# Moving two depthwise-conv accumulators into PSUM and forming the softplus step on the vector engine alone, with its semaphores merged

A Trainium2 kernel in raw Bass, reviewed for correctness before it was run.

## The reference

~~~python
import numpy as np
import jax
import jax.numpy as jnp
def _softmax(x, axis=-1):
    return jax.nn.softmax(x, axis=axis)
def _gelu(x):
    return jax.nn.gelu(x, approximate=True)
def _silu(x):
    return jax.nn.silu(x)
def _sigmoid(x):
    return jax.nn.sigmoid(x)
def _layernorm(x, axis=-1, eps=1e-05):
    m = jnp.mean(x, axis=axis, keepdims=True)
    v = jnp.var(x, axis=axis, keepdims=True)
    return (x - m) / jnp.sqrt(v + eps)
def _scatter_add(tgt, idx, src, axis=0):
    return tgt.at[idx].add(src)
def _segment_sum(src, seg, n):
    return jax.ops.segment_sum(src, seg, n)
kernel_name = 'mk_metaformer_d1_conv_nhwc768_r2_e43b19'
def setup_inputs(seed: int=0):
    np.random.seed(seed)
    _w = jnp.asarray
    def _rec_inputs():
        import jax
        import jax.numpy as jnp
        _gk = jax.random.key(seed)
        x = -0.0004039 + 1 * jax.random.normal(jax.random.fold_in(_gk, 1), (4, 32, 32, 384), jnp.float32)
        return x
    x = _rec_inputs()
    def _L0_conv_setup():
        import jax, jax.numpy as jnp
        import numpy as np
        B_, H_, W_, DM = (4, 32, 32, 384)
        DI = int(0.5 * DM)
        N = 16
        R = -(-DM // 16)
        K = 4
        def selective_scan(xs, dts, As, Bs, Cs, Dsk):
            u = jnp.moveaxis(xs, -1, 0)
            d = jnp.moveaxis(dts, -1, 0)
            Bt = jnp.moveaxis(Bs, -1, 0)
            Ct = jnp.moveaxis(Cs, -1, 0)
            def step(h, inp):
                u_t, d_t, B_t, C_t = inp
                dA = jnp.exp(d_t[..., None] * As)
                h = h * dA + (d_t * u_t)[..., None] * B_t[:, :, None, :]
                y = jnp.einsum('bkcn,bkn->bkc', h, C_t)
                return (h, y)
            h0 = jnp.zeros(u.shape[1:] + (As.shape[-1],), u.dtype)
            _, ys = jax.lax.scan(step, h0, (u, d, Bt, Ct))
            ys = jnp.moveaxis(ys, 0, -1)
            return ys + Dsk[None, :, :, None] * xs
        key = jax.random.key(seed)
        ks = jax.random.split(key, 8)
        s = lambda i, shape, sc=0.02: jax.random.normal(ks[i], shape, jnp.float32) * sc
        return dict(x=jax.random.normal(ks[0], (B_, H_, W_, DM), jnp.float32), in_proj_w=s(1, (2 * DI, DM)), conv_w=s(2, (DI, 1, 3, 3)), conv_b=jnp.zeros((DI,), jnp.float32), x_proj_w=s(3, (K, R + 2 * N, DI)), dt_projs_w=s(4, (K, DI, R)), dt_projs_b=s(5, (K, DI)), A_logs=jnp.log(jnp.tile(jnp.arange(1, N + 1, dtype=jnp.float32)[None, :], (K * DI, 1))), Ds=jnp.ones((K * DI,), jnp.float32), out_norm_g=jnp.ones((DI,), jnp.float32), out_norm_b=jnp.zeros((DI,), jnp.float32), out_proj_w=s(6, (DM, DI)))
    _L0_conv_all = _L0_conv_setup()
    _L0_conv_in = {k: v for k, v in _L0_conv_all.items() if k in ('in_proj_w', 'conv_w', 'conv_b', 'x_proj_w', 'dt_projs_w', 'dt_projs_b', 'A_logs', 'Ds', 'out_norm_g', 'out_norm_b', 'out_proj_w')}
    del _L0_conv_all
    def _L0_ffn_setup():
        import jax, jax.numpy as jnp
        import numpy as np
        NUM_EXPERT = 8
        TOP_K = 1
        key = jax.random.key(seed)
        ks = jax.random.split(key, 6)
        B, S, D, E, F = (8, 1024, 384, 8, 469)
        scale = 0.02
        return {'x': jax.random.normal(ks[0], (B, S, D), dtype=jnp.float32), 'Wg': jax.random.normal(ks[1], (E, D), dtype=jnp.float32) * scale, 'bg': jnp.zeros((E,), dtype=jnp.float32), 'W1': jax.random.normal(ks[2], (E, F, D), dtype=jnp.float32) * scale, 'W2': jax.random.normal(ks[3], (E, F, D), dtype=jnp.float32) * scale, 'W3': jax.random.normal(ks[4], (E, D, F), dtype=jnp.float32) * scale}
    _L0_ffn_all = _L0_ffn_setup()
    _L0_ffn_in = {k: v for k, v in _L0_ffn_all.items() if k in ('Wg', 'bg', 'W1', 'W2', 'W3')}
    del _L0_ffn_all
    return {'x': x, 'L0_conv_in_proj_w': _L0_conv_in['in_proj_w'], 'L0_conv_conv_w': _L0_conv_in['conv_w'], 'L0_conv_conv_b': _L0_conv_in['conv_b'], 'L0_conv_x_proj_w': _L0_conv_in['x_proj_w'], 'L0_conv_dt_projs_w': _L0_conv_in['dt_projs_w'], 'L0_conv_dt_projs_b': _L0_conv_in['dt_projs_b'], 'L0_conv_A_logs': _L0_conv_in['A_logs'], 'L0_conv_Ds': _L0_conv_in['Ds'], 'L0_conv_out_norm_g': _L0_conv_in['out_norm_g'], 'L0_conv_out_norm_b': _L0_conv_in['out_norm_b'], 'L0_conv_out_proj_w': _L0_conv_in['out_proj_w'], 'L0_ffn_Wg': _L0_ffn_in['Wg'], 'L0_ffn_bg': _L0_ffn_in['bg'], 'L0_ffn_W1': _L0_ffn_in['W1'], 'L0_ffn_W2': _L0_ffn_in['W2'], 'L0_ffn_W3': _L0_ffn_in['W3']}
def reference(x, L0_conv_in_proj_w, L0_conv_conv_w, L0_conv_conv_b, L0_conv_x_proj_w, L0_conv_dt_projs_w, L0_conv_dt_projs_b, L0_conv_A_logs, L0_conv_Ds, L0_conv_out_norm_g, L0_conv_out_norm_b, L0_conv_out_proj_w, L0_ffn_Wg, L0_ffn_bg, L0_ffn_W1, L0_ffn_W2, L0_ffn_W3):
    import jax
    import jax.numpy as jnp
    def _L0_conv_ref(x, in_proj_w, conv_w, conv_b, x_proj_w, dt_projs_w, dt_projs_b, A_logs, Ds, out_norm_g, out_norm_b, out_proj_w):
        import jax, jax.numpy as jnp
        import numpy as np
        B_, H_, W_, DM = (4, 32, 32, 384)
        DI = int(0.5 * DM)
        N = 16
        R = -(-DM // 16)
        K = 4
        def selective_scan(xs, dts, As, Bs, Cs, Dsk):
            u = jnp.moveaxis(xs, -1, 0)
            d = jnp.moveaxis(dts, -1, 0)
            Bt = jnp.moveaxis(Bs, -1, 0)
            Ct = jnp.moveaxis(Cs, -1, 0)
            def step(h, inp):
                u_t, d_t, B_t, C_t = inp
                dA = jnp.exp(d_t[..., None] * As)
                h = h * dA + (d_t * u_t)[..., None] * B_t[:, :, None, :]
                y = jnp.einsum('bkcn,bkn->bkc', h, C_t)
                return (h, y)
            h0 = jnp.zeros(u.shape[1:] + (As.shape[-1],), u.dtype)
            _, ys = jax.lax.scan(step, h0, (u, d, Bt, Ct))
            ys = jnp.moveaxis(ys, 0, -1)
            return ys + Dsk[None, :, :, None] * xs
        B, H, W, _ = x.shape
        L = H * W
        xz = x @ in_proj_w.T
        xh, z = jnp.split(xz, 2, axis=-1)
        xc = jnp.transpose(xh, (0, 3, 1, 2))
        xc = jax.lax.conv_general_dilated(xc, conv_w, (1, 1), 'SAME', feature_group_count=DI)
        xc = jax.nn.silu(xc + conv_b[None, :, None, None])
        x_flat = xc.reshape(B, DI, L)
        x_t = jnp.transpose(xc, (0, 1, 3, 2)).reshape(B, DI, L)
        x_hwwh = jnp.stack([x_flat, x_t], 1)
        xs = jnp.concatenate([x_hwwh, jnp.flip(x_hwwh, -1)], 1)
        x_dbl = jnp.einsum('bkdl,kcd->bkcl', xs, x_proj_w)
        dts, Bs, Cs = jnp.split(x_dbl, [R, R + N], axis=2)
        dts = jnp.einsum('bkrl,kdr->bkdl', dts, dt_projs_w)
        dts = jax.nn.softplus(dts + dt_projs_b[None, :, :, None])
        As = -jnp.exp(A_logs).reshape(K, DI, N)
        out_y = selective_scan(xs, dts, As, Bs, Cs, Ds.reshape(K, DI))
        inv_y = jnp.flip(out_y[:, 2:4], -1)
        wh_y = jnp.transpose(out_y[:, 1].reshape(B, DI, W, H), (0, 1, 3, 2)).reshape(B, DI, L)
        invwh_y = jnp.transpose(inv_y[:, 1].reshape(B, DI, W, H), (0, 1, 3, 2)).reshape(B, DI, L)
        y = out_y[:, 0] + inv_y[:, 0] + wh_y + invwh_y
        y = jnp.transpose(y, (0, 2, 1)).reshape(B, H, W, DI)
        mu = y.mean(-1, keepdims=True)
        var = y.var(-1, keepdims=True)
        y = (y - mu) / jnp.sqrt(var + 1e-05) * out_norm_g + out_norm_b
        y = y * jax.nn.silu(z)
        return y @ out_proj_w.T
    def _L0_ffn_ref(x, Wg, bg, W1, W2, W3):
        import jax, jax.numpy as jnp
        import numpy as np
        NUM_EXPERT = 8
        TOP_K = 1
        B, S, D = x.shape
        E = Wg.shape[0]
        xf = x.reshape(B * S, D)
        gate = xf @ Wg.T + bg
        vals, idx = jax.lax.top_k(gate, TOP_K)
        probs = jax.nn.softmax(vals, axis=-1)
        dispatch = jnp.sum(jax.nn.one_hot(idx, E, dtype=x.dtype) * probs[..., None], axis=1)
        h = jax.nn.silu(jnp.einsum('td,efd->tef', xf, W1)) * jnp.einsum('td,efd->tef', xf, W2)
        out = jnp.einsum('tef,edf,te->td', h, W3, dispatch)
        return out.reshape(B, S, D)
    def _gn(v, G=32, eps=1e-05):
        B_, H_, W_, C_ = v.shape
        g = v.reshape(B_, H_, W_, G, C_ // G)
        m = jnp.mean(g, axis=(1, 2, 4), keepdims=True)
        s = jnp.var(g, axis=(1, 2, 4), keepdims=True)
        return ((g - m) / jnp.sqrt(s + eps)).reshape(v.shape)
    def _ln_c(v, eps=1e-06):
        m = jnp.mean(v, axis=-1, keepdims=True)
        s = jnp.var(v, axis=-1, keepdims=True)
        return (v - m) / jnp.sqrt(s + eps)
    def _ln_t(v, eps=1e-05):
        m = jnp.mean(v, axis=-1, keepdims=True)
        s = jnp.var(v, axis=-1, keepdims=True)
        return (v - m) / jnp.sqrt(s + eps)
    def _to_tokens(v):
        B_, H_, W_, C_ = v.shape
        return v.reshape(B_, H_ * W_, C_)
    def _from_tokens(t, like):
        return t.reshape(like.shape)
    x = x + _L0_conv_ref(_ln_c(x), L0_conv_in_proj_w, L0_conv_conv_w, L0_conv_conv_b, L0_conv_x_proj_w, L0_conv_dt_projs_w, L0_conv_dt_projs_b, L0_conv_A_logs, L0_conv_Ds, L0_conv_out_norm_g, L0_conv_out_norm_b, L0_conv_out_proj_w)
    t = _to_tokens(x)
    t = t + _L0_ffn_ref(_ln_t(t), L0_ffn_Wg, L0_ffn_bg, L0_ffn_W1, L0_ffn_W2, L0_ffn_W3)
    x = _from_tokens(t, x)
    return x
_drawn_inputs = setup_inputs
def setup_inputs(seed=0):
    import zlib
    import numpy as np
    out = dict(_drawn_inputs(seed))
    spreads = {'L0_conv_conv_b': (0.0, 0.1),
     'L0_conv_Ds': (1.0, 0.6),
     'L0_conv_out_norm_g': (1.0, 0.6),
     'L0_conv_out_norm_b': (0.0, 0.8),
     'L0_ffn_bg': (0.0, 0.469)}
    factors = {'L0_conv_conv_w': 3.58,
     'L0_conv_x_proj_w': 64.0,
     'L0_conv_dt_projs_w': 64.0,
     'L0_conv_dt_projs_b': 200.0,
     'L0_conv_A_logs': 64.0}
    for name, (base, spread) in spreads.items():
        noise = np.random.default_rng([zlib.crc32(name.encode()), seed]).standard_normal(out[name].shape)
        drawn = base * np.exp(spread * noise) if base else spread * noise
        out[name] = jnp.asarray(drawn.astype(out[name].dtype))
    for name, factor in factors.items():
        out[name] = (out[name] * factor).astype(out[name].dtype)
    return out
~~~

## The kernel before

This version passed the check below.

Parts that the change does not touch are left out, as marked.

~~~python
from contextlib import ExitStack
import concourse.bass as bass
from concourse import mybir
F32 = mybir.dt.float32
BF16 = mybir.dt.bfloat16
I32 = mybir.dt.int32
U32 = mybir.dt.uint32
ALU = mybir.AluOpType
ACT = mybir.ActivationFunctionType
AX_X = mybir.AxisListType.X
P = 128
NB, HH, WW, DM = 4, 32, 32, 384
L = HH * WW
DI, NS, R, ND = 192, 16, 24, 4
PAIRS = NB // 2
CG = 3
KC = DM // P
TT = L // P
HALF = 512
NE, F = 8, 469
FC = 4
TOK = NB * L
TILES = TOK // P
NT = TILES + NE
PW = WW + 2
IN_ARENA = 5
RING, B_RING, C_RING = 7, 4, 6
GROUPS_OF_PAIR = 4 * 2
BY_GPSIMD = (1, 4, 7, 10, 13)
KORDER = (0, 2, 1, 3)
PREP = (0, 1, 2, 3)
ROW = DM + 2
MEAN, RSTD = DM, DM + 1
MAX_LOG = 80.5
F_LAST = F - (FC - 1) * P
def build(nc, x, w_in, conv_w, conv_b, w_xd, w_dt, bias_row, a_log, d_skip, ln_g, ln_b, w_out,
          w_gate, b_gate, w1, w2, w3, sel, ident_d, half_ones, tri_d, out):
    ctx = ExitStack()
    with ctx:
        def sb(name, shape, dt=F32):
            return ctx.enter_context(nc.sbuf_tensor(name, shape, dt))
        def sem(name):
            return ctx.enter_context(nc.semaphore(name))
        def sems(*ns):
            return [sem(n) for n in ns]
        z_dram = nc.dram_tensor("z_dram", [P, CG * L], F32, kind="Internal").ap()
        bc_dram = nc.dram_tensor("bc_dram", [ND, 4 * NS, L], F32, kind="Internal").ap()
        step_dram = nc.dram_tensor("step_dram", [ND, 2, P, CG * L], F32, kind="Internal").ap()
        t_dram = nc.dram_tensor("t_dram", [TOK, ROW], F32, kind="Internal").ap()
# ... lines 50 to 66 left out
        ARENA = 51640
# ... lines 68 to 74 left out
        GL = CG * L
        g3 = lambda ap: ap.rearrange("p (j l) -> p j l", j=CG)
        xin = [carve(GL).rearrange("p (t c) -> p t c", t=TT) for _ in range(2)]
        ring_at = top[0]
# ... lines 79 to 94 left out
        A = carve(ND * CG * NS).rearrange("p (k j n) -> p k j n", k=ND, j=CG)
# ... lines 96 to 104 left out
        X3 += [xcT[:, i * CG * HALF:(i + 1) * CG * HALF].rearrange("p (j l) -> p j l", j=CG)
               for i in range(RING - IN_ARENA)]
        delta3, du3 = ([g3(t) for t in ts_] for ts_ in (delta, du))
        xc3, y3 = g3(xc), g3(y)
        yT3 = delta3[0]
        xnT = [arena[:, ring_at + b * GL:ring_at + (b + 1) * GL].rearrange("p (k l) -> p k l", k=KC)
               for b in range(2)]
        pad_at = ring_at + 2 * GL
        padf = arena[:, pad_at:pad_at + CG * PW * PW]
        pad = padf.rearrange("p (j h w) -> p j h w", j=CG, h=PW)
        acc3 = delta3[0]
        taps_at = pad_at + CG * PW * PW
        tap = [arena[:, taps_at + i * L:taps_at + (i + 1) * L] for i in range(2)]
        win = du[0][:, 0:KC * DM].rearrange("p (k m) -> p k m", k=KC)
        zs = arena[:, taps_at + 2 * L:taps_at + 2 * L + GL]
        zs3 = g3(zs)
        assert taps_at + 2 * L + GL <= bc_at + (B_RING + C_RING) * HALF
        xcT3 = g3(xcT)
        E = [arena[:, b * GL:(b + 1) * GL] for b in range(2)]
        one_e = arena[:, ring_at:ring_at + GL]
        ln_e = arena[:, ring_at + GL:ring_at + 2 * GL]
        wxd = y[:, 0:CG * ND * P].rearrange("p (k j m) -> p k j m", k=ND, j=CG)
        wdt = y[:, CG * ND * P:2 * CG * ND * P].rearrange("p (k j m) -> p k j m", k=ND, j=CG)
# ... lines 128 to 130 left out
        sq = du[1]
        sq3 = g3(sq)
        yz3 = sq3
        std = carve(L)
# ... lines 135 to 176 left out
        hid = [carve(F) for _ in range(2)]
        hidT = [carve(FC * P).rearrange("p (k m) -> p k m", k=FC) for _ in range(2)]
        yo = [carve(DM) for _ in range(2)]
        first_rows = sb("first_rows", [P, 4], U32)
        move = sb("move", [P, 4, 2], U32)
        gap = sb("gap", [P, 4])
        psum = ctx.enter_context(nc.psum_tensor("psum", [P, 8, HALF], F32))
        bank = [psum[:, i, :] for i in range(8)]
        Yps, dups, dA = psum[:, 0:CG, :], psum[:, CG:2 * CG, :], [bank[6], bank[7]]
        V3 = [psum[:, 2 + 2 * j:4 + 2 * j, :].rearrange("p h n -> p (h n)") for j in range(CG)]
        s_const, s_setup, s_vset, s_alog = sems("const_loaded", "setup_done", "dve_setup", "a_log_clamped")
        s_x = sems("x_loaded_0", "x_loaded_1")
        s_var, s_std, s_xn, s_xTps, s_xT, s_win, s_proj, s_xh, s_z, s_zst, s_pad, s_conv, s_xc, s_xcr = sems(
            "var_ready", "std_ready", "xn_ready", "xT_in_psum", "xT_ready", "win_loaded", "proj_in_psum",
            "xh_ready", "z_ready", "z_stored", "pad_cleared", "conv_done", "xc_columns_ready",
            "xc_rows_ready")
        (s_wprep, s_xdps, s_xd, s_vps, s_abs, s_e, s_ln, s_u, s_vread, s_relu, s_delta,
         s_delta_v, s_du) = sems(
            "prep_weights", "xd_in_psum", "xd_ready", "dt_in_psum", "abs_ready",
            "exp_ready", "ln_ready", "one_plus_e_ready", "dt_read", "relu_ready", "delta_of_pool_ready",
            "delta_of_dve_ready", "du_ready")
        s_bcst = [sem(f"bc_stored_{k}") for k in range(ND)]
        s_b = [sem(f"b_loaded_{u}") for u in range(B_RING)]
        s_c = [sem(f"c_loaded_{u}") for u in range(C_RING)]
        s_dst = sems("delta_stored_0", "delta_stored_1")
        s_dust = sems("du_stored_0", "du_stored_1")
        s_steps = sems("step_loaded_0", "step_loaded_1")
        s_dups, s_dA, s_dbv, s_dbp, s_scan, s_state, s_hc, s_xfree, s_yev, s_skipw = sems(
            "du_in_psum", "dA_ready", "input_of_dve", "input_of_pool", "scan_done", "state_kept", "hc_ready",
            "x_slot_free", "y_taken", "skip_weights")
        s_mean, s_yc, s_sq, s_var2, s_std2, s_yn, s_yg, s_zld, s_yz, s_yzp = sems(
            "mean_in_psum", "yc_ready", "sq_ready", "var_in_psum",
            "std2_ready", "yn_ready", "yg_ready", "z_loaded", "yz_ready", "yz_of_pool_ready")
        s_xr = sems("x_again_0", "x_again_1")
        s_ops, s_t, s_tv, s_ts, s_cols, s_tn, s_tTps, s_tT, s_gps, s_gate, s_tst = sems(
            "out_in_psum", "t_ready", "t_var_ready", "t_std_ready", "row_columns", "tn_ready",
            "tnT_in_psum", "tnT_ready", "gate_in_psum", "gate_ready", "t_stored")
        s_prod, s_taps, s_vch, s_ach, s_iota = sems(
            "tap_product", "taps_summed", "dve_chain", "act_chain", "iotas_ready")
        s_wl, s_hot, s_cum, s_slot, s_tile, s_num, s_sorted, s_first = sems(
            "expert_weights", "hot_ready", "counts_in_psum", "slots_ready", "tile_of_token", "numbers_ready",
            "order_in_psum", "first_rows_ready")
        s_xs = [sem(f"xs_loaded_{i}") for i in range(4)]
        s_yst = sems("y_tile_stored_0", "y_tile_stored_1")
        s_gap, s_xnn, s_eTps, s_eT, s_h, s_sil, s_hid, s_hTps, s_hT, s_yps, s_yo = sems(
            "gap_written", "tile_normed", "xsT_in_psum", "xsT_ready", "hidden_in_psum", "silu_ready", "hidden_ready",
            "hiddenT_in_psum", "hiddenT_ready", "y_tile_in_psum", "y_tile_ready")
        N_CONST = 13
        BY_POOL = CG - 1
        ORDER = (0, BY_POOL, 1)
        GROUPS = 2 * TT // 4
        STEPS = ND * 2 * NS
        def place(s):
            kk, first = s // (2 * NS), (s // NS) % 2 == 0
            return kk, s // NS, int(first == (KORDER[kk] >= 2)), s % NS, first
        def inputs_before(c, by_pool):
            of_pool = c // NS * len(BY_GPSIMD) + sum(n < c % NS for n in BY_GPSIMD)
            return of_pool if by_pool else c - of_pool
        def states_before(c):
            return c // (2 * NS) * NS + min(c % (2 * NS), NS)
        block = ctx.enter_context(nc.Block())
        @block.sync
        def _(sp):
# ... lines 240 to 246 left out
            sp.dma_start(win, w_in).then_inc(s_win, 16)
            for dst, src in ((mean_w[:, :], half_ones), (tri[:, :], tri_d), (A, a_log),
                             (cw, conv_w), (cb, conv_b), (brow, bias_row), (dsk, d_skip), (lng, ln_g),
                             (lnb, ln_b), (wout, w_out), (wg[:, :, :], w_gate),
                             (bg[:, :], b_gate.partition_broadcast(P))):
                sp.dma_start(dst, src).then_inc(s_const, 16)
            for p in range(PAIRS):
                if p:
                    sp.wait_ge(s_ops, 16 * p)
                sp.dma_start(wxd, w_xd).then_inc(s_wprep, 16)
                sp.dma_start(wdt[0:64], w_dt).then_inc(s_wprep, 16)
                sp.wait_ge(s_z, 6 * (p + 1))
                if p:
                    sp.wait_ge(s_zld, 16 * p)
                    sp.wait_ge(s_tst, 16 * 2 * GROUPS)
                sp.dma_start(z_dram, zs).then_inc(s_zst, 16)
                def store_steps(i):
                    if i < ND - 1:
                        sp.wait_ge(s_delta, CG * ((ND - 1) * p + i + 1))
                    else:
                        sp.wait_ge(s_delta_v, CG * (p + 1))
                    sp.dma_start(step_dram[i, 0], delta[i % 2]).then_inc(s_dst[i % 2], 16)
                    sp.wait_ge(s_du, CG * (ND * p + i + 1))
                    sp.dma_start(step_dram[i, 1], du[i % 2]).then_inc(s_dust[i % 2], 16)
                def load_steps(g):
                    kk, _, half, _, _ = place(g * NS)
                    count = 16 * (2 * p + kk // 2 + 1)
                    sp.wait_ge(s_dst[kk % 2], count)
                    sp.wait_ge(s_dust[kk % 2], count)
                    for q in range(2):
                        src = g3(step_dram[kk, q])[:, :, half * HALF:(half + 1) * HALF]
                        sp.dma_start(steps[g % 2][q], src).then_inc(s_steps[g % 2], 16)
                def load_rows(s, to, row, loaded):
# ... lines 280 to 283 left out
                def load_b(s):
                    c = STEPS * p + s
                    if s >= B_RING:
                        by_pool = (s - B_RING) % NS in BY_GPSIMD
                        sp.wait_ge(s_dbp if by_pool else s_dbv, inputs_before(c - B_RING + 1, by_pool))
                    load_rows(s, Bs[c % B_RING], 0, s_b[c % B_RING])
                def load_c(s):
# ... lines 291 to 294 left out
                for i in range(ND):
                    sp.wait_ge(s_xd, 2 * (ND * p + i + 1))
                    sp.dma_start(bc_dram[PREP[i]], xd[i % 2][64:128, :]).then_inc(s_bcst[i], 16)
                    if i:
# ... lines 299 to 348 left out
        def _(g):
# ... lines 350 to 354 left out
            for p in range(PAIRS):
# ... lines 356 to 358 left out
                for t in range(1, 9):
                    g.wait_ge(s_prod, 9 * p + t + 1)
                    if t > 1:
                        g.wait_ge(s_taps, 8 * p + t - 1)
                    g.tensor_tensor(acc3[:, BY_POOL, :], acc3[:, BY_POOL, :], tap[t % 2], ALU.add).then_inc(s_taps, 1)
                for i, kk in enumerate(PREP):
                    if i >= 2:
                        g.wait_ge(s_dust[i % 2], 16 * (2 * p + 1))
                    for j in range(CG):
                        n, d = CG * (ND * p + i) + j + 1, delta3[i % 2][:, j, :]
                        if i < ND - 1:
                            done = CG * ((ND - 1) * p + i) + j + 1
                            g.wait_ge(s_relu, n)
                            g.wait_ge(s_ln, n)
                            g.tensor_tensor(d, d, g3(ln_e)[:, j, :], ALU.add).then_inc(s_delta, 1)
                            g.wait_ge(s_delta, done)
                        else:
                            g.wait_ge(s_delta_v, CG * p + j + 1)
                        g.tensor_tensor(du3[i % 2][:, j, :], d, (xc3 if kk < 2 else xcT3)[:, j, :], ALU.mult)\
                         .then_inc(s_du, 1)
                def input_of(s):
                    _, gr, _, n, _ = place(s)
                    c = STEPS * p + s
                    g.wait_ge(s_steps[gr % 2], 32 * (GROUPS_OF_PAIR // 2 * p + gr // 2 + 1))
                    g.wait_ge(s_b[c % B_RING], 32 * (c // B_RING + 1))
                    if c >= RING:
                        g.wait_ge(s_xfree, c - RING + 1)
# ... lines 386 to 402 left out
                for h in range(2):
                    cs = slice(h * HALF, (h + 1) * HALF)
                    g.wait_ge(s_yg, 2 * CG * p + CG * h + 1)
                    for b in range(2):
                        src = slice(64 * b, 64 * b + 64)
                        ins = g.tensor_tensor(yz3[0:64, b, cs], y3[src, 0, cs], g3(z2)[src, 0, cs], ALU.mult)
                    ins.then_inc(s_yzp, 1)
            g.wait_ge(s_ops, 16 * PAIRS)
# ... lines 411 to 442 left out
        def _(a):
# ... lines 444 to 452 left out
            for p in range(PAIRS):
# ... lines 454 to 463 left out
                def xh_out(q):
                    j, h = ORDER[q // 2], q % 2
                    a.wait_ge(s_proj, p * 12 + q + 1)
                    a.activation(pad[:, j, 1 + 16 * h:17 + 16 * h, 1:1 + WW],
                                 bank[2 + q].rearrange("p (h w) -> p h w", w=WW), ACT.Copy).then_inc(s_xh, 1)
                def z_out(q):
                    a.wait_ge(s_proj, p * 12 + 6 + q + 1)
                    j, h = q // 2, q % 2
                    a.activation(zs3[:, j, h * HALF:(h + 1) * HALF], bank[2 + q], ACT.Silu).then_inc(s_z, 1)
                def product(t):
                    src = pad[:, BY_POOL, t // 3:t // 3 + HH, t % 3:t % 3 + WW]
                    if t == 0:
                        a.wait_ge(s_xh, p * 6 + 4)
                        a.activation(acc3[:, BY_POOL, :].rearrange("p (h w) -> p h w", w=WW), src, ACT.Identity,
                                     bias=cb[:, BY_POOL:BY_POOL + 1], scale=cw[:, BY_POOL, 0:1]).then_inc(s_prod, 1)
                        return
                    if t >= 3:
                        a.wait_ge(s_taps, 8 * p + t - 2)
                    a.activation(tap[t % 2].rearrange("p (h w) -> p h w", w=WW), src, ACT.Copy,
                                 scale=cw[:, BY_POOL, t:t + 1]).then_inc(s_prod, 1)
                a.wait_ge(s_pad, p + 1)
                if p == 0:
# ... lines 486 to 497 left out
                z_out(5)
                if p:
                    a.wait_ge(s_gps, 16 * p)
                for j in ORDER:
                    if j == BY_POOL:
                        a.wait_ge(s_taps, 8 * (p + 1))
                    else:
                        a.wait_ge(s_conv, p * (CG - 1) + j + 1)
                    a.activation(xcT3[:, j, :].rearrange("p (w h) -> p w h", w=WW),
                                 acc3[:, j, :].rearrange("p (h w) -> p w h", w=WW), ACT.Silu).then_inc(s_xc, 1)
                    if j != ORDER[-1]:
                        a.activation(xc3[:, j, :], acc3[:, j, :], ACT.Silu).then_inc(s_xcr, 1)
                j = ORDER[-1]
                a.activation(xc3[:, j, :], acc3[:, j, :], ACT.Silu).then_inc(s_xcr, 1)
                a.preload_act_table_set("natural_log_exp_and_others")
                if p == 0:
                    a.wait_ge(s_alog, 1)
                    own(a.activation(A, A, ACT.Exp))
                    own(a.mul(A, A, -1.0))
                def xd_out(i):
                    c = ND * p + i
                    if i >= 2:
                        a.wait_ge(s_vps, CG * (c - 1))
                        a.wait_ge(s_bcst[i - 2], 16 * (p + 1))
                    for h in range(2):
                        cs = slice(h * HALF, (h + 1) * HALF)
                        a.wait_ge(s_xdps, 2 * c + h + 1)
                        a.activation(xd[i % 2][:, cs], bank[h], ACT.Identity, bias=brow).then_inc(s_xd, 1)
                if p:
                    a.wait_ge(s_tst, 16 * 2 * GROUPS)
                xd_out(0)
                for i in range(ND):
                    c, par = ND * p + i, i % 2
                    E3 = g3(E[par])
                    if i >= 2:
                        a.wait_ge(s_relu, CG * (c - 1))
                    for j in range(CG):
                        a.wait_ge(s_vps, CG * c + j + 1)
                        a.activation(E3[:, j, :], V3[j], ACT.Abs).then_inc(s_abs, 1)
                    if 0 < i < ND - 1:
                        xd_out(i + 1)
                    for j in range(CG):
                        a.wait_ge(s_abs, CG * c + j + 1)
                        a.activation(E3[:, j, :], E3[:, j, :], ACT.Exp, scale=-1.0).then_inc(s_e, 1)
                    if i == 0:
                        xd_out(1)
                    for j in range(CG):
                        n = CG * c + j + 1
                        a.wait_ge(s_e, n)
                        if i:
                            a.wait_ge(s_relu, n - CG)
                            a.wait_ge(s_delta, CG * ((ND - 1) * p + i - 1) + j + 1)
                        a.activation(g3(one_e)[:, j, :], E3[:, j, :], ACT.Identity, bias=one[:, :]).then_inc(s_u, 1)
                        a.activation(g3(ln_e)[:, j, :], E3[:, j, :], ACT.Ln, bias=one[:, :]).then_inc(s_ln, 1)
                def du_to_psum(g):
                    a.wait_ge(s_steps[g % 2], 32 * (GROUPS_OF_PAIR // 2 * p + g // 2 + 1))
                    if p or g:
                        a.wait_ge(s_dbv, inputs_before(STEPS * p + g * NS, False))
                    a.activation(dups, steps[g % 2][1], ACT.Copy).then_inc(s_dups, 1)
                def exp(s, j):
                    kk, g, _, n, _ = place(s)
# ... lines 559 to 563 left out
                def keep_state(s):
                    kk, _, _, n, _ = place(s)
                    c = STEPS * p + s
                    at = 0 if KORDER[kk] >= 2 else HALF - 1
                    a.wait_ge(s_scan, CG * (c + 1))
                    a.activation(state[:, n, :], X3[c % RING][:, :, at], ACT.Copy).then_inc(s_state, 1)
                def y_out(g):
                    kk, _, half, _, _ = place(g * NS)
                    cs, rows = slice(half * HALF, (half + 1) * HALF), slice(16 * half, 16 * half + 16)
                    a.wait_ge(s_xfree, STEPS * p + (g + 1) * NS)
                    if kk % 2 == 0:
                        a.activation((yT3 if kk else y3)[:, :, cs], Yps, ACT.Copy).then_inc(s_yev, 1)
                        return
                    for j in range(CG):
                        to = (y3 if kk == 3 else yT3)[:, j, :].rearrange("p (v u) -> p u v", v=WW)[:, rows, :]
                        ins = a.activation(to, Yps[:, j, :].rearrange("p (u v) -> p u v", v=WW), ACT.Copy)
                    ins.then_inc(s_yev, 1)
                a.wait_ge(s_vread, CG * ND * (p + 1))
                a.wait_ge(s_dst[0], 16 * (2 * p + 2))
                for s in range(STEPS):
                    kk, g, _, n, first = place(s)
                    if s == 0:
                        du_to_psum(0)
                    if n == NS - 1 and g + 1 < GROUPS_OF_PAIR:
                        du_to_psum(g + 1)
                    exp(s, 0)
                    exp(s, 1)
# ... lines 591 to 629 left out
            def silu(n, u):
                a.wait_ge(s_h, n * 2 + 1)
                a.activation(act1[u], bank[1 + u][:, 0:F], ACT.Silu).then_inc(s_sil, 1)
            xsT_out(0, 0)
            xsT_out(1, 1)
            a.preload_act_table(ACT.Silu)
            with a.Fori(0, NT // 2 - 1) as i:
                for u in range(2):
# ... lines 638 to 643 left out
        def _(v):
# ... lines 645 to 651 left out
            def norm_stats(p, b):
# ... lines 653 to 660 left out
                v.tensor_scalar(rstd_in[:, b * TT:(b + 1) * TT], mv_in[:, b * TT:(b + 1) * TT, 1], 1e-6, None,
                                ALU.add).then_inc(s_var, 1)
            def norm_rows(p, b):
                cols = slice(b * TT, (b + 1) * TT)
                v.wait_ge(s_std, 2 * p + b + 1)
                own(v.reciprocal(rstd_in[:, cols], rstd_in[:, cols]))
                for t in range(TT):
                    q = b * TT + t
                    v.tensor_scalar(xin[b][:, t, :], xin[b][:, t, :], mv_in[:, q, 0:1], rstd_in[:, q:q + 1],
                                    ALU.subtract, ALU.mult).then_inc(s_xn, 1)
            for p in range(PAIRS):
                if p == 0:
# ... lines 673 to 675 left out
                if p == 0:
                    v.wait_ge(s_const, 16 * N_CONST)
                    v.tensor_scalar(A, A, MAX_LOG, None, ALU.min).then_inc(s_alog, 1)
                    for k in range(1, ND):
                        own(v.tensor_tensor(dsk[:, 0, :], dsk[:, 0, :], dsk[:, k, :], ALU.add))
                    for j in range(CG):
                        ins = v.tensor_scalar(skipw[:, j, :], ident[:, :], dsk[:, 0, j:j + 1], None, ALU.mult)
                    ins.then_inc(s_skipw, 1)
                for j in range(CG - 1):
                    v.wait_ge(s_xh, p * 6 + (2 if j == 0 else 6))
                    dst = acc3[:, j, :].rearrange("p (h w) -> p h w", w=WW)
                    for t in range(9):
                        src = pad[:, j, t // 3:t // 3 + HH, t % 3:t % 3 + WW]
                        if t == 0:
                            own(v.tensor_scalar(dst, src, cw[:, j, 0:1], cb[:, j:j + 1], ALU.mult, ALU.add))
                        else:
                            ins = v.scalar_tensor_tensor(dst, src, cw[:, j, t:t + 1], dst, ALU.mult, ALU.add)
                            if t < 8:
                                own(ins)
                    ins.then_inc(s_conv, 1)
                v.wait_ge(s_xcr, CG * (p + 1))
                for i in range(ND):
                    c, par = ND * p + i, i % 2
                    if i >= 2:
                        v.wait_ge(s_dst[par], 16 * (2 * p + 1))
                    for j in range(CG):
                        v.wait_ge(s_abs, CG * c + j + 1)
                        if i >= 2:
                            v.wait_ge(s_du, CG * (c - 2) + j + 1)
                        v.tensor_scalar(delta3[par][:, j, :], V3[j], 0.0, None, ALU.max).then_inc(s_vread, 1)
                    for j in range(CG):
                        v.wait_ge(s_u, CG * c + j + 1)
                        u3, e3 = g3(one_e)[:, j, :], g3(E[par])[:, j, :]
                        own(v.scalar_tensor_tensor(u3, u3, -1.0, e3, ALU.add, ALU.subtract))
                        d = delta3[par][:, j, :]
                        v.tensor_tensor(d, d, u3, ALU.subtract).then_inc(s_relu, 1)
                        if i == ND - 1:
                            v.wait_ge(s_relu, CG * c + j + 1)
                            v.wait_ge(s_ln, CG * c + j + 1)
                            v.tensor_tensor(d, d, g3(ln_e)[:, j, :], ALU.add).then_inc(s_delta_v, 1)
                v.wait_ge(s_ln, CG * ND * (p + 1))
                v.wait_ge(s_delta_v, CG * (p + 1))
                v.wait_ge(s_delta, CG * (ND - 1) * (p + 1))
                v.wait_ge(s_relu, CG * ND * (p + 1))
                v.wait_ge(s_du, CG * ND * (p + 1))
                def input_of(s):
                    _, g, _, _, _ = place(s)
                    c = STEPS * p + s
                    v.wait_ge(s_dups, GROUPS_OF_PAIR * p + g + 1)
                    v.wait_ge(s_b[c % B_RING], 32 * (c // B_RING + 1))
                    if c >= RING:
                        v.wait_ge(s_xfree, c - RING + 1)
                    v.tensor_tensor(X3[c % RING], dups, Bs[c % B_RING][:, None, :].to_broadcast([P, CG, HALF]),
                                    ALU.mult).then_inc(s_dbv, 1)
                def scans(s):
                    kk, _, _, n, first = place(s)
                    c, way = STEPS * p + s, -1 if KORDER[kk] >= 2 else 1
                    by_pool = n in BY_GPSIMD
                    v.wait_ge(s_dbp if by_pool else s_dbv, inputs_before(c + 1, by_pool))
                    if not first:
                        v.wait_ge(s_state, states_before(c - NS + 1))
                    for j in range(CG):
                        x = X3[c % RING][:, j, ::way]
                        v.wait_ge(s_dA, CG * c + j + 1)
                        v.tensor_tensor_scan(x, dA[(CG * c + j) % 2][:, ::way], x,
                                             0.0 if first else state[:, n, j:j + 1], ALU.mult, ALU.add)\
                         .then_inc(s_scan, 1)
                input_of(0)
# ... lines 744 to 750 left out
                for h in range(2):
                    cs = slice(h * HALF, (h + 1) * HALF)
                    v.wait_ge(s_mean, 2 * p + h + 1)
                    v.tensor_tensor(y3[:, :, cs], y3[:, :, cs],
                                    bank[h][:, None, :].to_broadcast([P, CG, HALF]), ALU.subtract)\
                     .then_inc(s_yc, 1)
                def scale(h):
# ... lines 758 to 763 left out
                def times_z(h):
                    cs = slice(h * HALF, (h + 1) * HALF)
                    v.wait_ge(s_yg, 2 * CG * p + CG * h + 2)
                    for b in range(2):
                        src = slice(64 * b, 64 * b + 64)
                        v.tensor_tensor(yz3[64:128, b, cs], y3[src, 1, cs], g3(z2)[src, 1, cs], ALU.mult)
                    v.wait_ge(s_yg, 2 * CG * p + CG * h + 3)
                    v.tensor_tensor(yz3[:, 2, cs], y3[:, 2, cs], g3(z2)[:, 2, cs], ALU.mult).then_inc(s_yz, 1)
                scale(0)
                scale(1)
# ... lines 774 to 780 left out
                for g in range(GROUPS):
                    rows, cols = range(4 * g, 4 * g + 4), slice(4 * g, 4 * g + 4)
                    for q in rows:
                        v.wait_ge(s_ops, 16 * p + q + 1)
                        v.tensor_tensor(trow[:, q, 0:DM], bank[4 + q % 4][:, 0:DM], trow[:, q, 0:DM], ALU.add)\
                         .then_inc(s_t, 1)
                    for q in rows:
# ... lines 788 to 792 left out
                    own(ins)
                    v.tensor_scalar(rstd[:, cols], mv[:, cols, 1], 1e-5, None, ALU.add).then_inc(s_tv, 1)
                    v.wait_ge(s_ts, GROUPS * p + g + 1)
                    own(v.reciprocal(rstd[:, cols], rstd[:, cols]))
                    for q in rows:
                        if q >= 4:
                            v.wait_ge(s_tTps, 16 * p + q - 3)
                        v.tensor_scalar(tn[q % 4], trow[:, q, 0:DM], mv[:, q, 0:1], rstd[:, q:q + 1],
                                        ALU.subtract, ALU.mult).then_inc(s_tn, 1)
                    v.tensor_copy(trow[:, cols, MEAN], mv[:, cols, 0])
                    v.tensor_copy(trow[:, cols, RSTD], rstd[:, cols]).then_inc(s_cols, 1)
# ... lines 804 to 807 left out
                v.tensor_tensor(gate[:, p * 2 * TT:(p + 1) * 2 * TT, :],
                                bank[2][:, 0:2 * TT * NE].rearrange("p (t e) -> p t e", e=NE),
                                bg[:, None, :].to_broadcast([P, 2 * TT, NE]), ALU.add).then_inc(s_gate, 1)
            v.wait_ge(s_gate, PAIRS)
            v.wait_ge(s_iota, 5)
# ... lines 813 to 854 left out
            own(v.scalar_tensor_tensor(number1, parts_f[:, 0:NT], float(P), parts_f[:, NT:2 * NT],
                                       ALU.mult, ALU.add))
            v.tensor_scalar(first_rows[:, :], number1[:, 0:4], -1.0, 0.0, ALU.add, ALU.max).then_inc(s_first, 1)
            own(v.tensor_scalar(is_pad, number1, 0.0, float(TOK + 1), ALU.is_equal, ALU.mult))
            v.memset(moves[:, NT - 4:NT, 1], 0.0)
            v.tensor_scalar(moves[:, 0:NT - 4, 1], number1[:, 4:NT], -1.0, 0.0, ALU.add, ALU.max)
            own(v.scalar_tensor_tensor(moves[:, :, 0], number1, -1.0, is_pad, ALU.add, ALU.add))
            def norm(n, k, f):
# ... lines 863 to 865 left out
                v.tensor_scalar(xn[k % 2], xs[k][:, 0:DM], xs[k][:, MEAN:MEAN + 1], xs[k][:, RSTD:RSTD + 1],
                                ALU.subtract, ALU.mult).then_inc(s_xnn, 1)
            def gated(n, k):
                u = k % 2
# ... lines 870 to 879 left out
            def y_out(n, k, stored):
                u = k % 2
                v.wait_ge(s_yps, n + 1)
                if stored is not None:
                    v.wait_ge(s_yst[u], stored * 16)
                at = slice(n, n + 1) if isinstance(n, int) else bass.ds(n, 1)
                v.tensor_scalar(move[:, k:k + 1, :], moves[:, at, :], 0.0, None, ALU.add)
                v.tensor_tensor(yo[u], bank[6 + u][:, 0:DM], xs[k][:, 0:DM], ALU.add).then_inc(s_yo, 1)
            for n in range(2):
                norm(n, n, 0)
# ... lines 890 to 908 left out
        def _(pe):
# ... lines 910 to 912 left out
            for p in range(PAIRS):
# ... lines 914 to 930 left out
                for g in range(12):
                    j, h = g // 2, g % 2
                    if j < CG:
                        j = ORDER[j]
                    if g >= 6:
                        pe.wait_ge(s_xh, p * 6 + g - 5)
# ... lines 937 to 941 left out
                    ins.then_inc(s_proj, 1)
                pe.wait_ge(s_wprep, 32 * (p + 1))
                def xd_rows(i):
                    kk, c = PREP[i], ND * p + i
                    src = xc3 if kk < 2 else xcT3
                    if i:
                        pe.wait_ge(s_xd, 2 * c)
                    for h in range(2):
                        for w, j in enumerate(ORDER):
                            if h == 0:
                                pe.wait_ge(s_xcr if kk < 2 else s_xc, CG * p + w + 1)
                            ins = pe.matmul(bank[h], wxd[:, KORDER[kk], j, :], src[:, j, h * HALF:(h + 1) * HALF],
                                            start=(w == 0), stop=(w == CG - 1))
                        ins.then_inc(s_xdps, 1)
                xd_rows(0)
                pe.wait_ge(s_z, 6 * (p + 1))
                for i in range(ND):
                    c = ND * p + i
                    if 0 < i < ND - 1:
                        xd_rows(i + 1)
                    pe.wait_ge(s_xd, 2 * c + 2)
                    for j in range(CG):
                        if i:
                            pe.wait_ge(s_vread, CG * (c - 1) + j + 1)
                        for h in range(2):
                            ins = pe.matmul(bank[2 + 2 * j + h], wdt[0:64, KORDER[PREP[i]], j, :],
                                            xd[i % 2][0:64, h * HALF:(h + 1) * HALF], start=True, stop=True)
                        ins.then_inc(s_vps, 1)
                    if i == 0:
                        xd_rows(1)
                def open_sums(s):
                    kk, g, half, _, _ = place(s)
                    cs = slice(half * HALF, (half + 1) * HALF)
                    if p or g:
                        pe.wait_ge(s_yev, GROUPS_OF_PAIR * p + g)
                    for j in range(CG):
                        lhs, src = (skipw[:, j, :], xc3) if kk == 0 else (ident[:, :], y3 if kk == 1 else yT3)
                        pe.matmul(bank[j], lhs, src[:, j, cs], start=True, stop=False, skip_group_check=True)
                def add_up(s):
                    n, c = s % NS, STEPS * p + s
                    if n == 0:
                        open_sums(s)
                    pe.wait_ge(s_hc, c + 1)
                    for j in range(CG):
                        ins = pe.matmul(bank[j], ident[:, :], X3[c % RING][:, j, :],
                                        start=False, stop=(n == NS - 1), skip_group_check=True)
                    ins.then_inc(s_xfree, 1)
                pe.wait_ge(s_vread, CG * ND * (p + 1))
                pe.wait_ge(s_xd, 2 * ND * (p + 1))
                pe.wait_ge(s_skipw, 1)
                for s in range(STEPS):
                    add_up(s)
                pe.wait_ge(s_yev, GROUPS_OF_PAIR * (p + 1))
                for h in range(2):
                    for j in range(CG):
                        ins = pe.matmul(bank[h], mean_w[:, :], y3[:, j, h * HALF:(h + 1) * HALF],
                                        start=(j == 0), stop=(j == CG - 1))
# ... lines 999 to 1056 left out
            def fetch_expert(n, u):
                at = expert_i[0:1, n:n + 1] if isinstance(n, int) else expert_i[0:1, bass.ds(n, 1)]
                pe.reg_load(expert_reg[u], at)
            def expert(u):
# ... lines 1061 to 1117 left out
def kernel(**inputs):
# ... lines 1119 to 1178 left out
    for name, v in arrays.items():
        feed["in_" + name] = v
        aps[name] = nc.dram_tensor("in_" + name, v.shape, mybir.dt.from_np(v.dtype), kind="ExternalInput").ap()
    out = nc.dram_tensor("out_0", (TOK, DM), F32, kind="ExternalOutput").ap()
# ... lines 1183 to 1186 left out
~~~

## The change

The change keeps the vector engine's two depthwise-convolution accumulators in PSUM (banks 0–1 and 2–3) while the group shared with GpSimd stays in SBUF. It also lets the vector engine finish each softplus by itself: it corrects the rounding of 1+e, folds the relu into the projection's PSUM banks in place, and adds the logarithm into `delta3`. One semaphore, `s_delta`, then replaces the separate "read", "relu", "pool delta" and "vector delta" signals. This takes work off GpSimd and off the shared SBUF port, and simplifies the waits.

~~~diff
--- before.py
+++ after.py
@@ -28,8 +28,10 @@
 GROUPS_OF_PAIR = 4 * 2
 BY_GPSIMD = (1, 4, 7, 10, 13)
 KORDER = (0, 2, 1, 3)
 PREP = (0, 1, 2, 3)
+BY_POOL = CG - 1
+ORDER = (0, BY_POOL, 1)
 ROW = DM + 2
 MEAN, RSTD = DM, DM + 1
 MAX_LOG = 80.5
 F_LAST = F - (FC - 1) * P
@@ -112,8 +114,10 @@
         pad_at = ring_at + 2 * GL
         padf = arena[:, pad_at:pad_at + CG * PW * PW]
         pad = padf.rearrange("p (j h w) -> p j h w", j=CG, h=PW)
         acc3 = delta3[0]
+        ACC = [None] * CG
+        ACC[BY_POOL] = acc3[:, BY_POOL, :]
         taps_at = pad_at + CG * PW * PW
         tap = [arena[:, taps_at + i * L:taps_at + (i + 1) * L] for i in range(2)]
         win = du[0][:, 0:KC * DM].rearrange("p (k m) -> p k m", k=KC)
         zs = arena[:, taps_at + 2 * L:taps_at + 2 * L + GL]
@@ -182,20 +186,21 @@
         gap = sb("gap", [P, 4])
         psum = ctx.enter_context(nc.psum_tensor("psum", [P, 8, HALF], F32))
         bank = [psum[:, i, :] for i in range(8)]
         Yps, dups, dA = psum[:, 0:CG, :], psum[:, CG:2 * CG, :], [bank[6], bank[7]]
+        for b, j in enumerate(ORDER):
+            if j != BY_POOL:
+                ACC[j] = psum[:, b:b + 2, :].rearrange("p h n -> p (h n)")
         V3 = [psum[:, 2 + 2 * j:4 + 2 * j, :].rearrange("p h n -> p (h n)") for j in range(CG)]
         s_const, s_setup, s_vset, s_alog = sems("const_loaded", "setup_done", "dve_setup", "a_log_clamped")
         s_x = sems("x_loaded_0", "x_loaded_1")
         s_var, s_std, s_xn, s_xTps, s_xT, s_win, s_proj, s_xh, s_z, s_zst, s_pad, s_conv, s_xc, s_xcr = sems(
             "var_ready", "std_ready", "xn_ready", "xT_in_psum", "xT_ready", "win_loaded", "proj_in_psum",
             "xh_ready", "z_ready", "z_stored", "pad_cleared", "conv_done", "xc_columns_ready",
             "xc_rows_ready")
-        (s_wprep, s_xdps, s_xd, s_vps, s_abs, s_e, s_ln, s_u, s_vread, s_relu, s_delta,
-         s_delta_v, s_du) = sems(
+        (s_wprep, s_xdps, s_xd, s_vps, s_abs, s_e, s_ln, s_u, s_delta, s_du) = sems(
             "prep_weights", "xd_in_psum", "xd_ready", "dt_in_psum", "abs_ready",
-            "exp_ready", "ln_ready", "one_plus_e_ready", "dt_read", "relu_ready", "delta_of_pool_ready",
-            "delta_of_dve_ready", "du_ready")
+            "exp_ready", "ln_ready", "one_plus_e_ready", "delta_ready", "du_ready")
         s_bcst = [sem(f"bc_stored_{k}") for k in range(ND)]
         s_b = [sem(f"b_loaded_{u}") for u in range(B_RING)]
         s_c = [sem(f"c_loaded_{u}") for u in range(C_RING)]
         s_dst = sems("delta_stored_0", "delta_stored_1")
@@ -221,10 +226,8 @@
         s_gap, s_xnn, s_eTps, s_eT, s_h, s_sil, s_hid, s_hTps, s_hT, s_yps, s_yo = sems(
             "gap_written", "tile_normed", "xsT_in_psum", "xsT_ready", "hidden_in_psum", "silu_ready", "hidden_ready",
             "hiddenT_in_psum", "hiddenT_ready", "y_tile_in_psum", "y_tile_ready")
         N_CONST = 13
-        BY_POOL = CG - 1
-        ORDER = (0, BY_POOL, 1)
         GROUPS = 2 * TT // 4
         STEPS = ND * 2 * NS
         def place(s):
             kk, first = s // (2 * NS), (s // NS) % 2 == 0
@@ -260,12 +263,9 @@
                     sp.wait_ge(s_zld, 16 * p)
                     sp.wait_ge(s_tst, 16 * 2 * GROUPS)
                 sp.dma_start(z_dram, zs).then_inc(s_zst, 16)
                 def store_steps(i):
-                    if i < ND - 1:
-                        sp.wait_ge(s_delta, CG * ((ND - 1) * p + i + 1))
-                    else:
-                        sp.wait_ge(s_delta_v, CG * (p + 1))
+                    sp.wait_ge(s_delta, CG * (ND * p + i + 1))
                     sp.dma_start(step_dram[i, 0], delta[i % 2]).then_inc(s_dst[i % 2], 16)
                     sp.wait_ge(s_du, CG * (ND * p + i + 1))
                     sp.dma_start(step_dram[i, 1], du[i % 2]).then_inc(s_dust[i % 2], 16)
                 def load_steps(g):
@@ -365,16 +365,9 @@
                     if i >= 2:
                         g.wait_ge(s_dust[i % 2], 16 * (2 * p + 1))
                     for j in range(CG):
                         n, d = CG * (ND * p + i) + j + 1, delta3[i % 2][:, j, :]
-                        if i < ND - 1:
-                            done = CG * ((ND - 1) * p + i) + j + 1
-                            g.wait_ge(s_relu, n)
-                            g.wait_ge(s_ln, n)
-                            g.tensor_tensor(d, d, g3(ln_e)[:, j, :], ALU.add).then_inc(s_delta, 1)
-                            g.wait_ge(s_delta, done)
-                        else:
-                            g.wait_ge(s_delta_v, CG * p + j + 1)
+                        g.wait_ge(s_delta, n)
                         g.tensor_tensor(du3[i % 2][:, j, :], d, (xc3 if kk < 2 else xcT3)[:, j, :], ALU.mult)\
                          .then_inc(s_du, 1)
                 def input_of(s):
                     _, gr, _, n, _ = place(s)
@@ -503,13 +496,13 @@
                         a.wait_ge(s_taps, 8 * (p + 1))
                     else:
                         a.wait_ge(s_conv, p * (CG - 1) + j + 1)
                     a.activation(xcT3[:, j, :].rearrange("p (w h) -> p w h", w=WW),
-                                 acc3[:, j, :].rearrange("p (h w) -> p w h", w=WW), ACT.Silu).then_inc(s_xc, 1)
+                                 ACC[j].rearrange("p (h w) -> p w h", w=WW), ACT.Silu).then_inc(s_xc, 1)
                     if j != ORDER[-1]:
-                        a.activation(xc3[:, j, :], acc3[:, j, :], ACT.Silu).then_inc(s_xcr, 1)
+                        a.activation(xc3[:, j, :], ACC[j], ACT.Silu).then_inc(s_xcr, 1)
                 j = ORDER[-1]
-                a.activation(xc3[:, j, :], acc3[:, j, :], ACT.Silu).then_inc(s_xcr, 1)
+                a.activation(xc3[:, j, :], ACC[j], ACT.Silu).then_inc(s_xcr, 1)
                 a.preload_act_table_set("natural_log_exp_and_others")
                 if p == 0:
                     a.wait_ge(s_alog, 1)
                     own(a.activation(A, A, ACT.Exp))
@@ -529,9 +522,9 @@
                 for i in range(ND):
                     c, par = ND * p + i, i % 2
                     E3 = g3(E[par])
                     if i >= 2:
-                        a.wait_ge(s_relu, CG * (c - 1))
+                        a.wait_ge(s_delta, CG * (c - 1))
                     for j in range(CG):
                         a.wait_ge(s_vps, CG * c + j + 1)
                         a.activation(E3[:, j, :], V3[j], ACT.Abs).then_inc(s_abs, 1)
                     if 0 < i < ND - 1:
@@ -544,10 +537,9 @@
                     for j in range(CG):
                         n = CG * c + j + 1
                         a.wait_ge(s_e, n)
                         if i:
-                            a.wait_ge(s_relu, n - CG)
-                            a.wait_ge(s_delta, CG * ((ND - 1) * p + i - 1) + j + 1)
+                            a.wait_ge(s_delta, n - CG)
                         a.activation(g3(one_e)[:, j, :], E3[:, j, :], ACT.Identity, bias=one[:, :]).then_inc(s_u, 1)
                         a.activation(g3(ln_e)[:, j, :], E3[:, j, :], ACT.Ln, bias=one[:, :]).then_inc(s_ln, 1)
                 def du_to_psum(g):
                     a.wait_ge(s_steps[g % 2], 32 * (GROUPS_OF_PAIR // 2 * p + g // 2 + 1))
@@ -577,9 +569,9 @@
                     for j in range(CG):
                         to = (y3 if kk == 3 else yT3)[:, j, :].rearrange("p (v u) -> p u v", v=WW)[:, rows, :]
                         ins = a.activation(to, Yps[:, j, :].rearrange("p (u v) -> p u v", v=WW), ACT.Copy)
                     ins.then_inc(s_yev, 1)
-                a.wait_ge(s_vread, CG * ND * (p + 1))
+                a.wait_ge(s_delta, CG * ND * (p + 1))
                 a.wait_ge(s_dst[0], 16 * (2 * p + 2))
                 for s in range(STEPS):
                     kk, g, _, n, first = place(s)
                     if s == 0:
@@ -682,9 +674,11 @@
                         ins = v.tensor_scalar(skipw[:, j, :], ident[:, :], dsk[:, 0, j:j + 1], None, ALU.mult)
                     ins.then_inc(s_skipw, 1)
                 for j in range(CG - 1):
                     v.wait_ge(s_xh, p * 6 + (2 if j == 0 else 6))
-                    dst = acc3[:, j, :].rearrange("p (h w) -> p h w", w=WW)
+                    if j:
+                        v.wait_ge(s_z, p * 6 + 2)
+                    dst = ACC[j].rearrange("p (h w) -> p h w", w=WW)
                     for t in range(9):
                         src = pad[:, j, t // 3:t // 3 + HH, t % 3:t % 3 + WW]
                         if t == 0:
                             own(v.tensor_scalar(dst, src, cw[:, j, 0:1], cb[:, j:j + 1], ALU.mult, ALU.add))
@@ -698,26 +692,18 @@
                     c, par = ND * p + i, i % 2
                     if i >= 2:
                         v.wait_ge(s_dst[par], 16 * (2 * p + 1))
                     for j in range(CG):
-                        v.wait_ge(s_abs, CG * c + j + 1)
+                        n = CG * c + j + 1
+                        v.wait_ge(s_u, n)
+                        u3, e3 = g3(one_e)[:, j, :], g3(E[par])[:, j, :]
+                        own(v.scalar_tensor_tensor(u3, u3, -1.0, e3, ALU.add, ALU.subtract))
+                        own(v.scalar_tensor_tensor(V3[j], V3[j], 0.0, u3, ALU.max, ALU.subtract))
                         if i >= 2:
                             v.wait_ge(s_du, CG * (c - 2) + j + 1)
-                        v.tensor_scalar(delta3[par][:, j, :], V3[j], 0.0, None, ALU.max).then_inc(s_vread, 1)
-                    for j in range(CG):
-                        v.wait_ge(s_u, CG * c + j + 1)
-                        u3, e3 = g3(one_e)[:, j, :], g3(E[par])[:, j, :]
-                        own(v.scalar_tensor_tensor(u3, u3, -1.0, e3, ALU.add, ALU.subtract))
-                        d = delta3[par][:, j, :]
-                        v.tensor_tensor(d, d, u3, ALU.subtract).then_inc(s_relu, 1)
-                        if i == ND - 1:
-                            v.wait_ge(s_relu, CG * c + j + 1)
-                            v.wait_ge(s_ln, CG * c + j + 1)
-                            v.tensor_tensor(d, d, g3(ln_e)[:, j, :], ALU.add).then_inc(s_delta_v, 1)
-                v.wait_ge(s_ln, CG * ND * (p + 1))
-                v.wait_ge(s_delta_v, CG * (p + 1))
-                v.wait_ge(s_delta, CG * (ND - 1) * (p + 1))
-                v.wait_ge(s_relu, CG * ND * (p + 1))
+                        v.wait_ge(s_ln, n)
+                        v.tensor_tensor(delta3[par][:, j, :], V3[j], g3(ln_e)[:, j, :], ALU.add).then_inc(s_delta, 1)
+                v.wait_ge(s_delta, CG * ND * (p + 1))
                 v.wait_ge(s_du, CG * ND * (p + 1))
                 def input_of(s):
                     _, g, _, _, _ = place(s)
                     c = STEPS * p + s
@@ -961,9 +947,9 @@
                         xd_rows(i + 1)
                     pe.wait_ge(s_xd, 2 * c + 2)
                     for j in range(CG):
                         if i:
-                            pe.wait_ge(s_vread, CG * (c - 1) + j + 1)
+                            pe.wait_ge(s_delta, CG * (c - 1) + j + 1)
                         for h in range(2):
                             ins = pe.matmul(bank[2 + 2 * j + h], wdt[0:64, KORDER[PREP[i]], j, :],
                                             xd[i % 2][0:64, h * HALF:(h + 1) * HALF], start=True, stop=True)
                         ins.then_inc(s_vps, 1)
@@ -985,9 +971,9 @@
                     for j in range(CG):
                         ins = pe.matmul(bank[j], ident[:, :], X3[c % RING][:, j, :],
                                         start=False, stop=(n == NS - 1), skip_group_check=True)
                     ins.then_inc(s_xfree, 1)
-                pe.wait_ge(s_vread, CG * ND * (p + 1))
+                pe.wait_ge(s_delta, CG * ND * (p + 1))
                 pe.wait_ge(s_xd, 2 * ND * (p + 1))
                 pe.wait_ge(s_skipw, 1)
                 for s in range(STEPS):
                     add_up(s)
~~~

## The check

The check is the build for the chip, then a run in the instruction-level simulator with its race detector on. The run must end, and the outputs must be finite and agree with the reference within bounds. The ways it can end:

A. it passes
B. a data race: two accesses to the same memory (SBUF, PSUM or DRAM) that nothing orders, a PSUM bank conflict among them
C. a semaphore race: a wait that different increments can meet, or an increment or clear that is not ordered with a wait and can change what the wait sees
D. deadlock or hang: instructions wait on each other for ever, whether the build finds the cycle, the simulator stops, or the run times out
E. NaN or inf turns up in an output or on the way
F. wrong values: finite, but they differ from the reference by more than the check allows
G. a read of memory that was never written or still holds another tile's data, or an access out of bounds
H. the build refuses the kernel: no space, an operand or instruction that the hardware rules do not allow, or a check of the builder such as low-precision accumulation
I. the chip stops the program with an error

## The review, before the run

**Conv accumulators, banks.** `ORDER` is (0, 2, 1), so `ACC[0]` is banks 0–1 and `ACC[1]` is banks 2–3. `ACC[2]` stays in `acc3`.

- **Banks 0–1, entry.** The vector engine starts after `s_xh >= 6p+2`. Those two projections cover both token halves. Each group holds 64 channels of both images, so every input transpose must already have been consumed, whichever bank it used.
- **Banks 0–1, exit.** `xd_rows(0)` writes bank 0 after `s_xcr >= CG*p+1`. That increment sits on the second of ScalarE's two reads of `ACC[0]`, and the `xcT3` read comes earlier in the same queue. The existing `y_out` already relies on one increment covering earlier work of the same engine.
- **Banks 2–3, entry.** These held xh groups 0 and 1, then z groups 0 and 1. The new `v.wait_ge(s_z, p * 6 + 2)` orders the first tap after `z_out(0)` and `z_out(1)`, provided z is evacuated in index order. PE's remaining z groups go to banks 4–7.
- **Banks 2–3, exit.** PE's next write is the dt product for i=0. It follows the `s_xcr >= CG*p+3` wait inside `xd_rows(0)`, which sits on the last read of `ACC[1]`.
- **Cycle?** ScalarE waits on `s_conv` only after `z_out(5)`, and PE's z groups wait only on `s_xh`. The new wait closes no loop.

**Softplus in V3.**

- The vector engine overwrites `V3[j]` after `s_u >= n`. ScalarE's Abs of that bank pair comes earlier in its queue and was also waited on through `s_abs`.
- PE rewrites `V3[j]` after `s_delta >= CG*(c-1)+j+1`. That increment is on the final add, the last reader of `V3[j]`.
- Both dependent steps on the same engine go through `own`.
- Each instruction has at most one PSUM tensor input and writes fp32, as the Trainium skill's PSUM page requires. Spanning two or three banks was already done by the V3 reads and the `dups` write.

**SBUF reuse.**

- `one_e` and `ln_e` are rewritten after `s_delta >= n-CG`, which follows the reads of both.
- `E[par]` is rewritten at i>=2 after `s_delta >= CG*(c-1)`, meaning all of i-2.
- `delta3[par]` is rewritten after `s_dst[par]` and `s_du >= CG*(c-2)+j+1`. These cover the store and the GpSimd reader.
- `delta3[0]` is first written after `s_xcr >= CG*(p+1)`, so the shared accumulator in `acc3` is dead.
- GpSimd's ring writes over `one_e` come after its own waits up to `s_delta = CG*ND*(p+1)`.

**Counts.** `s_delta` has one producer, which adds 3 per i, 12 per pair and 24 in all. The SP wait `CG*(ND*p+i+1)`, the GpSimd wait `n` and the phase waits `CG*ND*(p+1)` all match. For p=1, i=0 the first value awaited is 13, after 12 from pair 0.

**Deadlock over i.** dt(i) needs delta(i-1), which needs ScalarE's u and ln of i-1.
- At i=0 ScalarE also needs `xd_rows(1)`, which PE issues after dt(0).
- At i=2 the vector engine needs the store of delta(0). SP issues it after delta(0), and no visible wait before it needs anything from i=2.
- At i=3 it needs the store of delta(1). xd(2) precedes that store and is evacuated during i=1.

No cycle.

**Scan phase.** ScalarE writes banks 3–7 and PE writes banks 0–2 only after the full `s_delta`, so every V3 use is over. PE also keeps `s_xd >= 2*ND*(p+1)` for banks 0–1.

**Numerics.** The result is still (max(v,0) − ((u−1)−e)) + ln(1+e), in the same operation order. PSUM holds fp32, so nothing is rounded further. The first tap writes the whole accumulator, so no unwritten byte is read. Every later matmul group in these banks opens with `start=True`.

**Least trusted place.** `ACC[1]` in banks 2–3 depends on z evacuations in index order, and that part of the ScalarE schedule is not shown. A leftover use of a removed semaphore in unseen lines would stop the build, but every visible use was replaced.

Chances: A 90%, B 4%, C 1%, D 2%, E 0.5%, F 1%, G 0.5%, H 1%, I 0%.

Forecast: A.

## The result

The version passed the check. It also gave the right result on a Trainium2 chip.

## Why

The check passed, and the output was right on a chip. No run with a part left out is shown, so every slip named below is not run.

**Which banks the accumulators get.** `ACC[j] = psum[:, b:b + 2, :]` uses `b`, not `2 * b`, as the first bank. `ORDER` is (0, 2, 1) and the group shared with GpSimd is skipped at `b` = 1. That leaves `b` = 0 and `b` = 2, so banks 0–1 and 2–3 are disjoint. With the shared group last in `ORDER`, the pairs would have been 0–1 and 1–2, overlapping in bank 1.

**Entering banks 2–3.** `z_out(q)` reads `bank[2 + q]`, so z groups 0 and 1 sit in banks 2 and 3. By its printed wait, the projection loop lets a z group start once `s_xh` counts the matching xh group. The vector engine's older wait, `s_xh` at 6p+6, therefore says nothing about z. The added `v.wait_ge(s_z, p * 6 + 2)` holds the first tap until two z evacuations are done. Without it, the tap could meet PE's write or ScalarE's read of those banks.

**Leaving banks 0–3.** For each j, ScalarE reads the accumulator into `xcT3` first and into `xc3` second, and the second read carries `s_xcr`. `xd_rows(0)` waits for `s_xcr` at `CG * p + w + 1`. The first of these waits comes before bank 0 is written. The third, for j = 1, precedes the dt product into bank 2 in PE's program. A wait on `s_xc` instead would have released the bank with the `xc3` read still to come.

**The in-place fold.** ScalarE's `Abs` reads `V3[j]`, and its `Exp` waits on `s_abs`. The later `s_u` thus implies that the read is over, so dropping the vector engine's `s_abs` wait is safe. The vector engine then rewrites `V3[j]` and reads it again in the final add, which carries `s_delta`. PE waits for `s_delta` at `CG * (c - 1) + j + 1` before the next product. An increment on the fold would have let PE overwrite a value the add still needed. Both intermediate steps go through `own`.

**One semaphore for four.** `s_delta` has a single producer that adds 3 per i and 12 per pair. Every wait now counts `CG * ND * p` for earlier pairs. A leftover `(ND - 1) * p` in the second pair would have been met three increments early. The final add is the vector engine's read of `ln_e` and follows its reads of `one_e` and `E`, so the same count also frees those buffers.

**Operands and numbers.** The fold takes `V3[j]` from PSUM and `u3` from SBUF. The taps take `pad` from SBUF and the accumulator from PSUM. The Trainium skill's PSUM page says a second PSUM tensor input of a VectorE instruction is read as zeros without an error, so this split matters. The expression is unchanged: the maximum with zero, minus the rounding term, plus the logarithm, all in fp32.

The printed code does not settle which banks the input transposes use, in what order the z evacuations are issued, or how the second pair's projection overlaps the first pair's tail. The clean run with the race detector on covers these; no printed line does.

## On a chip

The chip gave the right result here, but the run does not show how much slack each ordering has. The Trainium skill's VectorE page reports stale reads between dependent vector instructions that have no semaphore between them, so the `own` calls on the tap chain and the fold matter on the chip; the body of `own` is not printed.

## The review in hindsight

The forecast of A was right. The deciding step was the entry and exit check of each bank pair, above all that the new `s_z` wait orders the first tap after z groups 0 and 1, together with placing `s_delta` on the last reader of `V3[j]`.

One support is weaker than stated. "Spanning two or three banks was already done by the V3 reads and the `dups` write" cites reads by ScalarE and the vector engine and a ScalarE write. A vector engine write across two banks is new among the printed lines, so neither is a precedent for it; the build and the chip run accepted it. The review also gives the two bank pairs correctly without noting that `b:b + 2` yields disjoint pairs only because the skipped group sits in the middle of `ORDER`.

## What to carry to other kernels

When an accumulator moves into PSUM, list each bank's last user before it and first user after it, and find a wait that covers each, including matmuls and evacuations that have nothing to do with the accumulator. When several semaphores become one, put the increment on the last reader of everything it frees and recount every wait for the second trip of the outer loop. Keep at most one PSUM tensor input per VectorE instruction, since on a chip a second one is read as zeros.
